# A change to a kernel

A Trainium2 kernel in raw Bass. Each change is traced through the code before it is run; then its result is given, and at the end why.

## The inputs

From the reference program:

~~~python
kernel_name = 'mk_conv_preact_d2_conv_nchw256_f6e5a5'
~~~

The reference program's inputs, by name, type and shape:

~~~text
x: float32 [1, 256, 96, 96]
L0_conv_Wq: float32 [256, 256]
L0_conv_bq: float32 [256]
L0_conv_Wk: float32 [256, 256]
L0_conv_bk: float32 [256]
L0_conv_Wv: float32 [256, 256]
L0_conv_bv: float32 [256]
L1_conv_Wc: float32 [256, 256]
L1_conv_bc: float32 [256]
L1_conv_Woff: float32 [4, 2, 256]
L1_conv_boff: float32 [4, 2]
L1_conv_Wwt: float32 [4, 256]
L1_conv_bwt: float32 [4]
~~~

## The kernel

This version passes the check below. Parts that the changes do not touch are left out, as marked.

~~~python
import itertools
from contextlib import ExitStack
import numpy as np
import concourse.bass as bass
from concourse import mybir
F32 = mybir.dt.float32
BF16 = mybir.dt.bfloat16
F32R = mybir.dt.float32r
U32 = mybir.dt.uint32
ALU = mybir.AluOpType
ACT = mybir.ActivationFunctionType
AX_X = mybir.AxisListType.X
ds = bass.ds
P = 128
C, H, W = 256, 96, 96
HW = H * W
CB = C // P
NT = HW // P
GROUPS = 32
PER_GROUP = C // GROUPS
EPS = 1e-5
# ... lines 22 to 26 left out
CHUNK = 512
NCH = HW // CHUNK
QCH = 768
NQ = HW // QCH
# ... lines 31 to 45 left out
    for _ in range(SPLITS):
# ... lines 47 to 52 left out
def shape_constants():
# ... lines 54 to 79 left out
    group = np.zeros((P, P), np.float32)
# ... lines 81 to 96 left out
def build(nc, x, WqT, bq, WvT, bv, WpT, bp, out):
    const = shape_constants()
    k_ = {n: nc.inline_tensor(a, name="const_" + n).ap() for n, a in const.items()}
    x_c = x.rearrange("a (t p) h w -> t p (a h w)", p=P)
    out_c = out.rearrange("a (t p) h w -> p (a t) (h w)", p=P)
    table = nc.dram_tensor("table", (HW + W, 2 * C), F32, kind="Internal").ap()
    with ExitStack() as ctx:
        def sb(name, shape, dt=F32):
            return ctx.enter_context(nc.sbuf_tensor(name, shape, dt))
        def sem(name):
            return ctx.enter_context(nc.semaphore(name))
        ps = ctx.enter_context(nc.psum_tensor("ps", [P, 8, CHUNK], F32))
        xs = sb("xs", [P, CB, HW])
        ident = sb("ident", [P, P])
        identb = sb("identb", [P, P], BF16)
        group = sb("group", [P, P])
        small = sb("small", [P, 256])
        wp = sb("wp", [P, CB, NPROJ])
        link_sem = sem("link_sem")
        linked = [0]
        def link(eng, ins):
            linked[0] += 1
            ins.then_inc(link_sem, 1)
            eng.wait_ge(link_sem, linked[0])
        def mark(ins):
            linked[0] += 1
            ins.then_inc(link_sem, 1)
            return linked[0]
        col = {}
        def column(name, n=1):
            if name not in col:
                col[name] = (sum(w for _, w in col.values()), n)
            a, w = col[name]
            return small[:, a:a + w]
        for nme in ("mean", "var", "rstd", "nmr", "mg", "mn", "sc", "bvp", "mean1", "var1", "rstd1", "nmr1"):
            column(nme, CB)
        for nme in ("d", "e", "std", "mx_", "ptp", "rp", "less_mn"):
            column(nme, CB)
        column("eps", 1)
        column("mv", 2 * CB)
        column("one", 1)
        column("eye3", 3)
        with ExitStack() as c0:
            def sb0(name, shape, dt=F32):
                return c0.enter_context(nc.sbuf_tensor(name, shape, dt))
            v = sb0("v", [P, CB, HW])
            pick_mask = sb0("pick_mask", [P, (3 * C + CHUNK) // 2])
# ... lines 144 to 146 left out
            wvs = sb0("wvs", [P, CB, C])
            bqs = sb0("bqs", [P, C], BF16)
            ones = sb0("ones", [P, P], BF16)
            with ExitStack() as c1:
# ... lines 151 to 153 left out
                wv = sb1("wv", [P, CB, C])
                stats = sb1("stats", [P, CB, NCH, 6])
                mxs = sb1("mxs", [P, CB, NQ])
                mns = sb1("mns", [P, CB, NQ])
                a_ring = [sb1(f"a_ring{i}", [P, QCH]) for i in range(2)]
                t_ring = [sb1(f"t_ring{i}", [P, QCH]) for i in range(2)]
                u_ring = [sb1(f"u_ring{i}", [P, QCH], BF16) for i in range(2)]
                bq_parts = sb1("bq_parts", [3, 3 * P])
                bq3 = sb1("bq3", [3, C])
# ... lines 163 to 170 stand in the diff
                bq_landed = sem("bq_landed")
                stats_done = sem("stats_done")
                mean_in = sem("mean_in")
# ... lines 174 to 180 stand in the diff
                bvp_out = sem("bvp_out")
                bvp_ready = sem("bvp_ready")
                abs_ready = sem("abs_ready")
                abs_free = sem("abs_free")
                minmax_done = sem("minmax_done")
                scale_ready = sem("scale_ready")
                a_seen = sem("a_seen")
                bias_step = sem("bias_step")
                u_ready = sem("u_ready")
                transposed = sem("transposed")
                qt_ready = sem("qt_ready")
                qt_free = sem("qt_free")
                v_psum = sem("v_psum")
                v_free = sem("v_free")
                cst_ready = sem("cst_ready")
# ... lines 196 to 217 stand in the diff
                        sp.dma_start(wp[:, :, :], WpT.rearrange("(t p) n -> p t n", p=P)).then_inc(bq_landed, 16)
                        sp.dma_start(pick, k_["pick"].bitcast(BF16)).then_inc(bq_landed, 16)
# ... lines 220 to 226 stand in the diff
                        V = nc.vector
                        V.memset(column("one"), 1.0).then_inc(cst_ready, 1)
                        V.memset(column("eps"), EPS).then_inc(cst_ready, 1)
# ... lines 230 to 267 stand in the diff
                                        .then_inc(minmax_done, 1)
                                    V.tensor_reduce(mns[:, t, ds(j * 2 + u, 1)], a_ring[u][:, :], AX_X, ALU.min) \
                                        .then_inc(abs_free, 1)
                            dve.wait_ge(minmax_done, NQ * (t + 1))
                            dve.wait_ge(abs_free, NQ * (t + 1))
                            one = slice(t, t + 1)
                            link(dve, V.tensor_reduce(column("mx_")[:, one], mxs[:, t, :], AX_X, ALU.max))
                            link(dve, V.tensor_reduce(column("mn")[:, one], mns[:, t, :], AX_X, ALU.min))
                            link(dve, V.tensor_tensor(column("ptp")[:, one], column("mx_")[:, one], column("mn")[:, one],
                                                      ALU.subtract))
                            link(dve, V.reciprocal(column("rp")[:, one], column("ptp")[:, one]))
                            link(dve, V.tensor_scalar(column("sc")[:, one], column("rp")[:, one],
                                                      LEVELS * (1 + 2.0 ** -22), None, ALU.mult))
                            link(dve, V.scalar_tensor_tensor(column("less_mn")[:, one], column("ptp")[:, one],
                                                             -(0.5 - 2.0 ** -16) / (LEVELS * (1 + 2.0 ** -22)),
                                                             column("mn")[:, one], ALU.mult, ALU.subtract))
                            dve.sem_inc(scale_ready, 1)
                        dve.sem_inc(u_ready, 2)
                        def rounded(n, u):
                            dve.wait_ge(abs_free, n + (CB * NQ + 1))
                            dve.wait_ge(transposed, n + 1)
                            V.tensor_scalar(u_ring[u][:, :], t_ring[u][:, :], ROUND, -ROUND,
                                            ALU.add, ALU.add).then_inc(u_ready, 1)
# ... lines 291 to 296 left out
                        with dve.Fori(1, CB * NQ // 2) as j:
                            for u in range(2):
                                q_out(j * 2 + (u - 2), u)
                                rounded(j * 2 + u, u)
                        for u in range(2):
                            q_out(CB * NQ - 2 + u, u)
                    @block.gpsimd
                    def _(pool):
                        G = nc.gpsimd
                        done = [0]
                        def chain(ins):
# ... lines 308 to 314 stand in the diff
                        chain(G.tensor_copy(bqp[1], bq_rest))
                        chain(G.tensor_tensor(bq_rest, bq_rest, bqp[1], ALU.subtract))
                        chain(G.tensor_copy(bqp[2], bq_rest))
                        for i in range(3):
                            o = bq_row if i else bq_sum
                            chain(G.tensor_scalar(o, bqp[i], column("eye3")[0:3, i:i + 1], 0.0, ALU.mult, ALU.add))
                            if i:
                                chain(G.tensor_tensor(bq_sum if i == 1 else bqs[0:3, :], bq_sum, bq_row, ALU.add))
                        for t in range(CB):
                            chain(G.tensor_scalar(wp[:, t, C:C + 2 * HEADS], wp[:, t, C:C + 2 * HEADS], W / (W - 1.0), 0.0, ALU.mult, ALU.add))
                        for t in range(CB):
                            pool.wait_ge(scale_ready, t + 1)
                            with pool.Fori(0, NQ // 2) as j:
                                for u in range(2):
                                    n = j * 2 + (t * NQ + u)
                                    pool.wait_ge(abs_ready, n + (CB * NQ + 1))
                                    pool.wait_ge(u_ready, n + 1)
                                    pool.sem_inc(a_seen, 1)
                                    nc.gpsimd.tensor_scalar(t_ring[u][:, :], a_ring[u][:, :], column("less_mn")[:, t:t + 1],
                                                            column("sc")[:, t:t + 1], ALU.add, ALU.mult).then_inc(abs_free, 1)
# ... lines 335 to 366 stand in the diff
                                act.wait_ge(abs_free, t * NQ + 2 * pair + u + CB * NQ + 1)
                                absolute(nxt[0], nxt[1], u)
                        for i in range(CB * FOURS):
# ... lines 370 to 389 stand in the diff
                                m = T.matmul(ps[:, 7, 4 + ob:5 + ob], wv[:, kb, ob * P:(ob + 1) * P],
                                             column("nmr")[:, kb:kb + 1], start=kb == 0, stop=kb == CB - 1)
                        m.then_inc(bvp_out, 1)
                        pe.wait_ge(wvs_ready, CB)
# ... lines 394 to 408 stand in the diff
                            for i in range(QT):
                                m = T.transpose(q_psum(u)[:, i * P:(i + 1) * P], u_ring[u][:, i * P:(i + 1) * P], identb[:, :])
                            m.then_inc(transposed, 1)
                        def v_quarter(n, chunk, i):
                            if i == 0:
                                pe.wait_ge(v_free, n + 2)
                            h, kb = i // 2, i % 2
                            m = T.matmul(ps[:, 4, h * (CHUNK // 2):(h + 1) * (CHUNK // 2)], wvs[:, kb, 0:P],
                                         xs[:, kb, ds(chunk * CHUNK + h * (CHUNK // 2), CHUNK // 2)], start=kb == 0, stop=kb == 1)
                            if i == 3:
                                m.then_inc(v_psum, 1)
                        def four_steps(t, j, last=False):
                            for i in range(4):
                                u = i % 2
                                n = j * 4 + (t * NQ + i)
                                if not (last and i == 3):
                                    turn(n + 1, 1 - u)
                                v_quarter(j + (PRE + t * FOURS), j + (PRE_CHUNKS + t * FOURS), i)
                                pe.wait_ge(qt_ready, n + 1)
                                for k in range(QT):
                                    m = T.matmul(coef_psum(t), ana[:, ds(j * (4 * QT) + (i * QT + k), 1), :]
                                                 .rearrange("p a n -> p (a n)"),
                                                 qt_ring[u][:, k, :], start=False, stop=False, skip_group_check=True)
                                m.then_inc(qt_free, 1)
                        def coef_psum(t):
                            return ps[:, 6, t * P:(t + 1) * P]
# ... lines 435 to 441 stand in the diff
                            with pe.Fori(0, FOURS - (t == CB - 1)) as j:
                                four_steps(t, j)
                            if t == CB - 1:
                                four_steps(t, FOURS - 1, last=True)
                            nothing(t, False)
            with ExitStack() as c3:
                SLOTS = 3
                stage_all = sb0("stage", [P, SLOTS, 4 * C])
                stage = [[stage_all[:, i, h * 2 * C:(h + 1) * 2 * C].rearrange("p (a c) -> p a c", a=2) for h in range(2)]
                         for i in range(SLOTS)]
                stats = sb0("stats1", [P, CB, NCH, 6])
# ... lines 453 to 456 left out
                ROUNDS = NCH // 3
                TPC = CHUNK // P
                LAG = 4
                def chunk_of(n):
                    return n % 3 * ROUNDS + n // 3
                def columns(n):
                    return slice(chunk_of(n) * CHUNK, (chunk_of(n) + 1) * CHUNK)
                with ExitStack() as c2:
# ... lines 465 to 468 left out
                    syn_ring = [sb2(f"syn_ring{i}", [STACK, CHUNK], F32R) for i in range(2)]
                    sq_ring = [sb2(f"sq_ring{i}", [P, CHUNK]) for i in range(2)]
                    coef = sb2("coef", [STACK, C])
                    s2_ring = [[sb2(f"s2_ring{i}{c}", [P, CHUNK]) for c in range(CB)] for i in range(2)]
# ... lines 473 to 492 left out
                mask_ready = sem("mask_ready")
                mask_psum = sem("mask_psum")
                y_ready = sem("y_ready")
                x1_ready = sem("x1_ready")
                stats1_done = sem("stats1_done")
                x1_turned = sem("x1_turned")
                stage_ready = sem("stage_ready")
# ... lines 500 to 507 stand in the diff
                def spread_banks(n):
                    return (6, 7) if n < NCH - LAG else ((0, 1), (2, 3), (4, 5), (0, 1))[n - (NCH - LAG)]
                def sb3(name, shape, dt=F32):
                    return c3.enter_context(nc.sbuf_tensor(name, shape, dt))
                QUAD = 4 * C
                FLOWS = slice(C, C + 2 * HEADS)
                HEADS_COLS = slice(C, NPROJ)
# ... lines 515 to 520 left out
                HALF = 5
                TURNS = []
                for t in range(NT + 1):
                    rest = [(t - 1, n) for n in range(HALF, ND[(t - 1) % 2])] if t > 0 else []
                    first = [(t, n) for n in range(HALF)] if t < NT else []
                    both = itertools.zip_longest(rest, first)
                    TURNS.append([a for two in both for a in two if a is not None])
                PLACE = {a: i for i, a in enumerate(itertools.chain(*TURNS))}
# ... lines 529 to 532 left out
                GROUP_OF = [g for g, n in enumerate(SIZES) for _ in range(n)]
# ... lines 534 to 541 left out
                bias = sb3("bias", [P, C])
# ... lines 543 to 559 left out
                places = [v_flat[:, i * QUAD:(i + 1) * QUAD] for i in range(CB * HW // QUAD)]
# ... lines 561 to 629 left out
                with nc.Block(no_gpsimd_drain=True) as block:
                    @block.sync
                    def _(sp):
                        sp.dma_start(sel[:, :, :], k_["sel"]).then_inc(sel_landed, 16)
                        sp.dma_start(bias_row[:, :], bp.rearrange("(a n) -> a n", a=1).broadcast_to([P, NPROJ])).then_inc(grid_landed, 16)
                        sp.dma_start(grid[:, :, :], k_["grid"]).then_inc(grid_landed, 16)
                        sp.wait_ge(zeros_ready, 1)
                        sp.dma_start(table[0:W, 0:C], zeros).then_inc(edges_stored, 16)
                        sp.dma_start(table[HW:HW + W, C:2 * C], zeros).then_inc(edges_stored, 16)
                        def store(n):
                            u = n % SLOTS
                            for h in range(2):
                                sp.wait_ge(stage_ready, 2 * n + h + 1)
# ... lines 643 to 649 left out
                        for p in range(LAST):
                            sp.wait_ge(out_ready, p + 1)
                            sp.dma_start(out_c[:, :, p * 2 * P:(p + 1) * 2 * P], xs[:, :, p * 2 * P:(p + 1) * 2 * P]) \
                                .then_inc(written[p // DONE_PAIRS], 16)
                        for i in range(2):
                            sp.wait_ge(out_ready, LAST + 1 + i)
                            here = slice((NT - 2 + i) * P, (NT - 1 + i) * P)
                            sp.dma_start(out_c[:, :, here], xs[:, :, here]).then_inc(written[LAST // DONE_PAIRS], 16)
                        for i in range(DONE_GROUPS):
                            sp.wait_ge(written[i], 16 * (DONE_PAIRS + (i == LAST // DONE_PAIRS)))
                    @block.gpsimd
                    def _(pool):
                        def synthesis(n):
                            nc.gpsimd.dma_start(syn_ring[n % 2][:, :], k_["syn"][:, columns(n)]).then_inc(syn_landed[n % 2], 16)
# ... lines 664 to 673 left out
                        for n in range(NCH + LAG):
# ... lines 675 to 680 left out
                            here = columns(n - LAG)
# ... lines 682 to 685 left out
                        for u in range(len(stored)):
                            pool.wait_ge(stored[u], 64 * (NCH // len(stored)))
# ... lines 688 to 704 left out
                    def _(dve):
# ... lines 706 to 713 left out
                        def square_sums(n):
                            for cb in range(CB):
# ... lines 716 to 718 left out
                                V.tensor_tensor(s2_ring[n % 2][cb][:, :], sq_ring[cb][:, :], ps[:, 2 * cb + 1, :],
                                                ALU.add).then_inc(s2_ready, 1)
# ... lines 721 to 745 left out
                        def product(n):
# ... lines 747 to 750 left out
                            V.scalar_tensor_tensor(v[:, :, columns(n)], ps[:, a:a + 2, :], 1.0, v[:, :, columns(n)],
                                                   ALU.add, ALU.mult).then_inc(y_ready, 1)
                        def stat(n):
                            for cb in range(CB):
                                dve.wait_ge(x1_ready, 2 * n + cb + 1)
                                V.bn_stats(stats[:, cb, n, :], xs[:, cb, columns(n)]).then_inc(stats1_done, 1)
# ... lines 757 to 774 left out
                        for t in range(CB):
                            dve.wait_ge(x1_ready, 2 * (NCH - 1) + t + 1)
                            V.bn_stats(stats[:, t, NCH - 1, :], xs[:, t, columns(NCH - 1)]).then_inc(stats1_done, 1)
                            dve.wait_ge(stats1_done, 2 * (NCH - 1) + t + 1)
# ... lines 779 to 783 left out
                        mv = column("mv").rearrange("p (t k) -> p k t", k=2)
                        link(dve, V.tensor_tensor(column("d"), mv[:, 0, :], ps[:, 0, 0:2], ALU.subtract))
                        link(dve, V.tensor_tensor(column("mean"), column("d"), column("d"), ALU.mult))
                        V.tensor_tensor(column("e"), column("mean"), mv[:, 1, :], ALU.add).then_inc(var1_in, 1)
                        link(dve, V.tensor_scalar(column("mg"), ps[:, 0, 0:2], -1.0, None, ALU.mult))
                        for t in range(CB):
                            V.tensor_scalar(first_x[:, t, :], xs[:, t, 0:P], column("mg")[:, t:t + 1], None,
                                            ALU.add).then_inc(first_ready, 1)
                        dve.wait_ge(std1_out, 1)
                        link(dve, V.reciprocal(column("rstd1"), column("std")))
                        V.tensor_tensor(wps[:, :, HEADS_COLS], wp[:, :, HEADS_COLS],
                                        column("rstd1")[:, :, None].broadcast_to([P, CB, NFLOW]), ALU.mult).then_inc(wps_ready, 1)
                        dve.wait_ge(wide_ready, 1)
                        for t in range(CB):
                            V.tensor_scalar(mg_wide[:, t, :], ones_row[:, :], column("mg")[:, t:t + 1], None,
                                            ALU.mult).then_inc(wide_ready, 1)
# ... lines 800 to 802 left out
                        def locate(g):
# ... lines 804 to 807 left out
                            V.tensor_tensor(pos[:, r, :], both, grid[:, t0:t0 + n, :], ALU.add).then_inc(flow_taken, 1)
# ... lines 809 to 812 left out
                            dve.wait_ge(link_sem, below)
                            rounded = mark(V.tensor_scalar(base[:, r, :], low[:, r, :], W - 2.0, ROUND, ALU.min, ALU.add))
                            dve.wait_ge(link_sem, beyond)
                            outside = mark(V.scalar_tensor_tensor(far[:, r, :], at, -1.0, far[:, r, :], ALU.is_lt, ALU.add))
                            dve.wait_ge(link_sem, rounded)
# ... lines 818 to 820 left out
                            dve.wait_ge(link_sem, outside)
                            link(dve, V.scalar_tensor_tensor(row[:, r, :], pairs_of(far[:, r, :], 0), SKIP, row[:, r, :],
                                                             ALU.mult, ALU.add))
                            V.scalar_tensor_tensor(index[:, t0:t0 + n, :], pairs_of(far[:, r, :], 1), SKIP, row[:, r, :],
                                                   ALU.mult, ALU.add).then_inc(index_ready, 1)
                            V.tensor_tensor(off[:, r, :], low[:, r, :], at, ALU.subtract).then_inc(off_ready, 1)
# ... lines 827 to 833 left out
                        def weigh(g):
# ... lines 835 to 842 left out
                            for i in range(2):
                                ins = V.tensor_tensor(wy[:, i, r, :], pairs_of(tent[:, i, r, :], 1), expo[:, r, :], ALU.mult)
                            link(dve, ins)
                            for i in range(2):
                                for j in range(2):
                                    ins = V.tensor_tensor(weights[:, t0:t0 + n, :, 2 * i + j], pairs_of(tent[:, i, r, :], 0),
                                                          wy[:, j, r, :], ALU.mult)
                            link(dve, ins)
                            V.tensor_reduce(wsum[:, t0:t0 + n], weights[:, t0:t0 + n, :, :].rearrange("p t k q -> p t (k q)"),
                                            AX_X, ALU.add).then_inc(weights_ready, 1)
# ... lines 853 to 863 left out
                        for t in range(CB):
                            V.tensor_scalar(wps[:, t, 0:C], wp[:, t, 0:C], column("rstd1")[:, t:t + 1], None,
                                            ALU.mult).then_inc(wps_ready, 1)
                        weigh(1)
                        dve.wait_ge(bias_out, 2)
                        V.tensor_copy(bias[:, :], ps[:, 3, 0:C]).then_inc(bias_ready, 1)
# ... lines 870 to 873 left out
                        def add(t, n):
# ... lines 875 to 885 left out
                            if n == 0:
                                if p >= 1:
                                    dve.wait_ge(added, added_by(t - 2, ND[i] - 1))
                                V.tensor_scalar(to, corner, weight, None, ALU.mult).then_inc(added, 1)
                            else:
                                dve.wait_ge(added, added_by(t, n - 1))
                                V.scalar_tensor_tensor(to, corner, weight, ps[:, DVE_SUM, i * C:(i + 1) * C],
                                                       ALU.mult, ALU.add).then_inc(added, 1)
# ... lines 894 to 899 left out
                        def result(p):
                            dve.wait_ge(projected, p + 1)
                            here = xs[:, :, p * 2 * P:(p + 1) * 2 * P]
                            V.tensor_tensor(here, ps[:, PROJECT[p % 2], :].rearrange("p (c n) -> p c n", c=CB), here,
                                            ALU.add).then_inc(out_ready, 1)
# ... lines 905 to 925 left out
                        for i in range(2):
                            dve.wait_ge(projected, LAST + 1 + i)
                            here = xs[:, :, (NT - 2 + i) * P:(NT - 1 + i) * P]
                            V.tensor_tensor(here, ps[:, LAST_PROJECT[i], 0:2 * P].rearrange("p (c n) -> p c n", c=CB), here,
                                            ALU.add).then_inc(out_ready, 1)
                    @block.scalar
                    def _(act):
                        S = nc.scalar
                        def v_out(i):
                            chunk, bank = LATE_V[i]
                            act.wait_ge(late_v_psum, i + 1)
                            S.activation(v[:, 1, chunk * CHUNK:(chunk + 1) * CHUNK], ps[:, bank, :], ACT.Identity,
                                         bias=column("bvp")[:, 1:2]).then_inc(late_v_out, 1)
# ... lines 939 to 945 left out
                        def root(n, cb):
                            act.wait_ge(s2_ready, 2 * n + cb + 1)
                            S.activation(s2_ring[n % 2][cb][:, :], s2_ring[n % 2][cb][:, :], ACT.Sqrt).then_inc(root_ready, 1)
# ... lines 949 to 952 left out
                        def leave(n, h):
# ... lines 954 to 956 left out
                            S.copy(stage[n % SLOTS][h].rearrange("p a c -> p (a c)"), ps[:, 6 + h, :]).then_inc(stage_ready, 1)
# ... lines 958 to 983 left out
                        S.activation(column("std"), ps[:, 3, 0:2], ACT.Sqrt, bias=column("eps")).then_inc(std1_out, 1)
                        def tents(g):
# ... lines 986 to 989 left out
                            S.activation(tent[:, 0, r, :], off[:, r, :], ACT.Abs).then_inc(dist_ready, 1)
                            S.activation(tent[:, 1, r, :], off[:, r, :], ACT.Abs, bias=column("one")).then_inc(dist_ready, 1)
                            act.wait_ge(expo_in, g + 1)
                            S.activation(expo[:, r, :], expo[:, r, :], ACT.Exp).then_inc(expo_out, 1)
# ... lines 994 to 1004 left out
                        def diag_sums(t):
                            if t >= DIAGS:
                                act.wait_ge(projected, (t - DIAGS) // 2 + 1)
                            S.activation(diag_sum[t % DIAGS], ident[:, :], ACT.Copy, scale=wsum[:, t:t + 1]).then_inc(sum_ready, 1)
                        def keep(p):
# ... lines 1010 to 1012 left out
                            S.copy(sample[p % 2].rearrange("p c n -> p (c n)"), ps[:, TURNED[p % 2], :]).then_inc(sample_ready, 1)
# ... lines 1014 to 1035 left out
                    def _(pe):
                        T = nc.tensor
                        def v_unit(i):
                            chunk, bank = LATE_V[i]
                            if i >= 2:
                                pe.wait_ge(late_v_out, i - 1)
                            for kb in range(CB):
                                m = T.matmul(ps[:, bank, :], wvs[:, kb, P:2 * P], xs[:, kb, chunk * CHUNK:(chunk + 1) * CHUNK],
                                             start=kb == 0, stop=kb == CB - 1)
                            m.then_inc(late_v_psum, 1)
                        def parts(n):
                            pe.wait_ge(syn_landed[n % 2], 16 * (n // 2 + 1))
                            for cb in range(CB):
                                if n >= 1:
                                    pe.wait_ge(s2_ready, 2 * (n - 1) + cb + 1)
                                for i in range(2):
                                    m = T.matmul(ps[:, 2 * cb + i, :], stack[:, i, cb * P:(cb + 1) * P], syn_ring[n % 2][:, :],
                                                 start=True, stop=True)
                                m.then_inc(parts_ready, 1)
                        def queries(n, h):
# ... lines 1056 to 1058 left out
                            for i in range(2 * h, 2 * h + 2):
                                o = ps[:, 4 + h, (i % 2) * C:(i % 2 + 1) * C]
                                T.matmul(o, ones[:, :], bqs[:, :], start=True, stop=False)
                                for kb in range(CB):
                                    m = T.matmul(o, s2_ring[n % 2][kb][:, i * P:(i + 1) * P], wq[:, kb, :], start=False,
                                                 stop=kb == CB - 1)
                            m.then_inc(q_ready, 1)
                        def mask_turn(r):
                            pe.wait_ge(m_ready, r + 1)
                            o = ps[0:SPLITS * BLOCKS, 5, 0:CHUNK // 2].bitcast(BF16)
                            for i in range(TPC):
                                m = T.transpose(o[:, i * P:(i + 1) * P], m_p[:, i, :, :].rearrange("p s b -> p (s b)"), identb[:, :])
                            m.then_inc(m_turned, 1)
                        def spread(n):
                            pe.wait_ge(mask_ready, n // 3 + 1)
                            if n >= NCH - LAG:
                                pe.wait_ge(s2_ready, 2 * NCH)
                                if n == NCH - 1:
                                    pe.wait_ge(y_ready, NCH - LAG + 1)
# ... lines 1078 to 1083 left out
                            for cb in range(CB):
                                m = T.matmul(ps[:, spread_banks(n)[cb], :], pick[:, n % 3, cb * P:(cb + 1) * P], mask,
                                             start=True, stop=True)
                            m.then_inc(mask_psum, 1)
                        def turn(n):
                            pe.wait_ge(x1_ready, 2 * n + 2)
                            if n + 1 < NCH - LAG:
                                pe.wait_ge(y_ready, n + 2)
                            for h in range(2):
                                if n >= NCH - LAG - 1:
                                    pe.wait_ge(stage_ready, 2 * (n - 1) + h + 1)
                                for a in range(2):
                                    for cb in range(CB):
                                        at = chunk_of(n) * CHUNK + (2 * h + a) * P
# ... lines 1098 to 1112 stand in the diff
                                parts(n + 1)
                            if n >= LAG:
                                spread(n - LAG)
                            elif n < len(STEP_V):
                                v_unit(len(EARLY_V) + n)
                            queries(n, 0)
                            if n >= 3 and n % 3 == 0:
                                mask_turn(n // 3 - 1)
# ... lines 1121 to 1125 left out
                        spread(NCH - LAG)
                        turn(NCH - LAG - 1)
                        mask_turn(ROUNDS - 1)
                        for n in range(NCH - LAG + 1, NCH):
                            spread(n)
                        for n in range(NCH - LAG, NCH):
                            turn(n)
                        pe.wait_ge(mean1_in, CB)
                        T.matmul(ps[:, 0, 0:2], group[:, :], column("mv").rearrange("p (t k) -> p k t", k=2)[:, 0, :],
                                 start=True, stop=True).then_inc(mean1_out, 1)
                        pe.wait_ge(var1_in, 1)
                        T.matmul(ps[:, 3, 0:2], group[:, :], column("e"), start=True, stop=True).then_inc(var1_out, 1)
                        def flows(t):
                            g = GROUP_OF[t]
                            i = t - FIRST[g]
                            if i == 0 and g >= UP_FRONT:
                                if g == UP_FRONT:
                                    pe.wait_ge(stage_ready, 2 * NCH)
                                else:
                                    pe.wait_ge(flow_taken, g)
                            for kb in range(CB):
                                m = T.matmul(ps[:, flow_bank(g), i * NFLOW:(i + 1) * NFLOW], xs[:, kb, t * P:(t + 1) * P],
                                             wps[:, kb, C:NPROJ], start=kb == 0, stop=kb == CB - 1)
                            m.then_inc(flow_psum, 1)
                        def broadcast_bias(cols, bank, row):
                            o = ps[:, bank, cols]
                            for kb in range(CB):
                                m = T.matmul(o, mg_wide[:, kb, :], wps[:, kb, cols], start=kb == 0, stop=kb == CB - 1 and not row)
                            if row:
                                m = T.matmul(o, ones_row[0:1, :], bias_row[0:1, cols], start=False, stop=True)
# ... lines 1156 to 1158 left out
                        for kb in range(CB):
                            m = T.matmul(ps[:, flow_bank(0), 0:NFLOW], first_x[:, kb, :], wps[:, kb, HEADS_COLS], start=kb == 0,
                                         stop=kb == CB - 1)
# ... lines 1162 to 1164 left out
                        pe.wait_ge(x1_ready, 2 * NCH)
# ... lines 1166 to 1269 left out
~~~

## The check

Each version is built for the chip and then run in the instruction-level simulator with its race detector on. The run must end, and the outputs must be finite and agree with the reference within bounds. A version can fail by a data race, a semaphore race, a deadlock, NaN or inf, wrong values, a read of memory that it has not written, or a refusal by the build. The simulator fills memory that was never written with NaN and refuses most reads of bytes that still belong to an earlier tile.

## Change 1, to the kernel above

~~~diff
--- before.py
+++ after.py
@@ -163,8 +163,8 @@
                 bq_rest, bq_sum, bq_row = (t_ring[1][0:3, i * C:(i + 1) * C] for i in range(3))
                 bqp = [bq_parts[:, i * P:(i + 1) * P].bitcast(BF16) for i in range(3)]
                 qt_ring = [sb1(f"qt_ring{i}", [P, QT, P], BF16) for i in range(2)]
-                PIECES = 6
-                x_landed = [[sem(f"x_landed{t}{i}") for i in range(PIECES)] for t in range(CB)]
+                PIECES = [[3] * 6, [3] * 5 + [2, 1]]
+                x_landed = [[sem(f"x_landed{t}{i}") for i in range(len(PIECES[t]))] for t in range(CB)]
                 w_landed = sem("w_landed")
                 ana_landed = sem("ana_landed")
                 c_landed = sem("c_landed")
@@ -174,7 +174,6 @@
                 mean_out = sem("mean_out")
                 var_in = sem("var_in")
                 var_out = sem("var_out")
-                std_in = sem("std_in")
                 std_out = sem("std_out")
                 norm_ready = sem("norm_ready")
                 wvs_ready = sem("wvs_ready")
@@ -196,22 +195,24 @@
                 def q_psum(slot):
                     return ps[:, 2 * slot, 0:QCH // 2].bitcast(BF16)
                 PRE_CHUNKS = NQ
-                PRE = CB * PRE_CHUNKS
+                AHEAD = 6
+                EXTRA = 2
+                PRE = CB * PRE_CHUNKS + EXTRA
                 FOURS = NQ // 4
                 assert NCH - PRE_CHUNKS == CB * FOURS
                 with nc.Block(no_gpsimd_drain=True) as block:
                     @block.sync
                     def _(sp):
-                        n = HW // PIECES
                         for t in range(CB):
-                            for i in range(PIECES):
-                                sp.dma_start(xs[:, t, i * n:(i + 1) * n], x_c[t][:, i * n:(i + 1) * n]) \
-                                    .then_inc(x_landed[t][i], 16)
-                                if t == 0 and i == 0:
-                                    sp.dma_start(group[:, :], k_["group"]).then_inc(c_landed, 16)
-                                    sp.dma_start(ident[:, :], k_["ident"]).then_inc(c_landed, 16)
-                        sp.dma_start(wv[:, :, :], WvT.rearrange("(t p) n -> p t n", p=P)).then_inc(w_landed, 16)
-                        sp.dma_start(column("bvp"), bv).then_inc(w_landed, 16)
+                            first = 0
+                            for i, n in enumerate(PIECES[t]):
+                                here = slice(first * CHUNK, (first + n) * CHUNK)
+                                sp.dma_start(xs[:, t, here], x_c[t][:, here]).then_inc(x_landed[t][i], 16)
+                                first += n
+                            if t == 0:
+                                sp.dma_start(group[:, :], k_["group"]).then_inc(c_landed, 16)
+                                sp.dma_start(wv[:, :, :], WvT.rearrange("(t p) n -> p t n", p=P)).then_inc(w_landed, 16)
+                                sp.dma_start(column("bvp"), bv).then_inc(w_landed, 16)
                         sp.dma_start(ana[:, :, :], k_["ana"].bitcast(BF16)).then_inc(ana_landed, 16)
                         sp.dma_start(identb[:, :], k_["identb"].bitcast(BF16)).then_inc(bq_landed, 16)
                         sp.dma_start(wq[:, :, :], WqT.rearrange("(t p) n -> p t n", p=P)).then_inc(bq_landed, 16)
@@ -220,7 +221,8 @@
                         for r in range(3):
                             sp.dma_start(bq3[r:r + 1, :], bq.rearrange("(a n) -> a n", a=1)).then_inc(bq_landed, 16)
                         sp.dma_start(column("eye3")[0:3, :], k_["ident"][0:3, 0:3]).then_inc(bq_landed, 16)
-                        sp.wait_ge(bq_landed, 16 * 8)
+                        sp.dma_start(ident[:, :], k_["ident"]).then_inc(bq_landed, 16)
+                        sp.wait_ge(bq_landed, 16 * 9)
                         sp.wait_ge(ana_landed, 16)
                     @block.vector
                     def _(dve):
@@ -230,38 +232,59 @@
                         V.memset(ones[:, :], 1.0).then_inc(cst_ready, 1)
                         V.memset(bqs[:, :], 0.0).then_inc(cst_ready, 1)
                         V.memset(mask, 0.0).then_inc(cst_ready, 1)
-                        per = NCH // PIECES
-                        for t in range(CB):
-                            for i in range(PIECES):
+                        def chunk_stats(t):
+                            j = 0
+                            for i, n in enumerate(PIECES[t]):
                                 dve.wait_ge(x_landed[t][i], 16)
-                                for j in range(i * per, (i + 1) * per):
+                                for _ in range(n):
                                     V.bn_stats(stats[:, t, j, :], xs[:, t, j * CHUNK:(j + 1) * CHUNK]).then_inc(stats_done, 1)
-                        dve.wait_ge(stats_done, NCH * CB)
-                        for t in range(CB):
+                                    j += 1
+                                    yield
+                        def greatest(n):
+                            dve.wait_ge(abs_ready, n + 1)
+                            V.tensor_reduce(mxs[:, 0, n:n + 1], a_ring[n][:, :], AX_X, ALU.max).then_inc(minmax_done, 1)
+                        def least(n):
+                            V.tensor_reduce(mns[:, 0, n:n + 1], a_ring[n][:, :], AX_X, ALU.min).then_inc(abs_free, 1)
+                        def normalise(t):
+                            dve.wait_ge(stats_done, NCH * (t + 1))
+                            mean, var = (column("mv")[:, 2 * t + i:2 * t + i + 1] for i in range(2))
+                            mg, d, e, nmr, rstd, std, sq = (column(n)[:, t:t + 1] for n in ("mg", "d", "e", "nmr", "rstd", "std", "mean"))
                             V.bn_aggr(column("mv")[:, 2 * t:2 * t + 2],
                                       stats[:, t, :, :].rearrange("p a b -> p (a b)")).then_inc(mean_in, 1)
-                        dve.wait_ge(mean_in, CB)
-                        dve.wait_ge(mean_out, 1)
-                        mv = column("mv").rearrange("p (t k) -> p k t", k=2)
-                        link(dve, V.tensor_copy(column("mg"), ps[:, 7, 0:2]))
-                        link(dve, V.tensor_tensor(column("d"), mv[:, 0, :], column("mg"), ALU.subtract))
-                        link(dve, V.tensor_tensor(column("mean"), column("d"), column("d"), ALU.mult))
-                        V.tensor_tensor(column("e"), column("mean"), mv[:, 1, :], ALU.add).then_inc(var_in, 1)
-                        dve.wait_ge(var_out, 1)
-                        V.tensor_scalar(column("var"), ps[:, 7, 2:4], EPS, None, ALU.add).then_inc(std_in, 1)
-                        dve.wait_ge(std_out, 1)
-                        link(dve, V.reciprocal(column("rstd"), column("std")))
-                        V.scalar_tensor_tensor(column("nmr"), column("mg"), -1.0, column("rstd"), ALU.mult, ALU.mult) \
-                            .then_inc(norm_ready, 1)
-                        dve.wait_ge(w_landed, 32)
-                        for t in range(CB):
-                            V.tensor_scalar(wvs[:, t, :], wv[:, t, :], column("rstd")[:, t:t + 1], None,
-                                            ALU.mult).then_inc(wvs_ready, 1)
-                        dve.wait_ge(norm_ready, 1)
+                            dve.wait_ge(mean_in, t + 1)
+                            yield
+                            dve.wait_ge(mean_out, t + 1)
+                            link(dve, V.tensor_tensor(d, mean, ps[:, 7, t:t + 1], ALU.subtract))
+                            link(dve, V.tensor_tensor(sq, d, d, ALU.mult))
+                            V.tensor_tensor(e, sq, var, ALU.add).then_inc(var_in, 1)
+                            link(dve, V.tensor_copy(mg, ps[:, 7, t:t + 1]))
+                            yield
+                            dve.wait_ge(std_out, t + 1)
+                            link(dve, V.reciprocal(rstd, std))
+                            V.scalar_tensor_tensor(nmr, mg, -1.0, rstd, ALU.mult, ALU.mult).then_inc(norm_ready, 1)
+                            if t == 0:
+                                dve.wait_ge(w_landed, 32)
+                            V.tensor_scalar(wvs[:, t, :], wv[:, t, :], rstd, None, ALU.mult).then_inc(wvs_ready, 1)
+                            yield
+                        for _ in chunk_stats(0):
+                            pass
+                        first_norm = normalise(0)
+                        for j, _ in enumerate(chunk_stats(1)):
+                            if j in (0, 2, 5):
+                                next(first_norm)
+                        second_norm = normalise(1)
+                        next(second_norm)
+                        greatest(0)
+                        next(second_norm)
+                        least(0)
+                        next(second_norm)
+                        greatest(1)
+                        dve.wait_ge(norm_ready, CB)
                         dve.wait_ge(bvp_out, 1)
                         V.tensor_tensor(column("bvp"), column("bvp"), ps[:, 7, 4:6], ALU.add).then_inc(bvp_ready, 1)
+                        least(1)
                         for t in range(CB):
-                            with dve.Fori(0, NQ // 2) as j:
+                            with dve.Fori(t == 0, NQ // 2) as j:
                                 for u in range(2):
                                     dve.wait_ge(abs_ready, j * 2 + (t * NQ + u + 1))
                                     V.tensor_reduce(mxs[:, t, ds(j * 2 + u, 1)], a_ring[u][:, :], AX_X, ALU.max) \
@@ -308,7 +331,7 @@
                             done[0] += 1
                             ins.then_inc(bias_step, 1)
                             pool.wait_ge(bias_step, done[0])
-                        pool.wait_ge(bq_landed, 16 * 8)
+                        pool.wait_ge(bq_landed, 16 * 9)
                         pool.wait_ge(cst_ready, 5)
                         chain(G.tensor_copy(bqp[0], bq3[:, :]))
                         chain(G.tensor_tensor(bq_rest, bq3[:, :], bqp[0], ALU.subtract))
@@ -335,32 +358,44 @@
                     @block.scalar
                     def _(act):
                         S = nc.scalar
-                        act.wait_ge(std_in, 1)
-                        S.activation(column("std"), column("var"), ACT.Sqrt).then_inc(std_out, 1)
+                        def deviation(t):
+                            act.wait_ge(var_out, t + 1)
+                            S.activation(column("std")[:, t:t + 1], ps[:, 7, 2 + t:3 + t], ACT.Sqrt, bias=column("eps")) \
+                                .then_inc(std_out, 1)
                         def absolute(t, j, u):
                             S.activation(a_ring[u][:, :], xs[:, t, ds(j * (2 * QCH) + u * QCH, QCH)], ACT.Abs,
                                          scale=column("rstd")[:, t:t + 1], bias=column("nmr")[:, t:t + 1]).then_inc(abs_ready, 1)
-                        def v_out(n, chunk, ob, slot):
+                        def v_out(n, chunk, ob, bank):
                             act.wait_ge(v_psum, n + 1)
-                            S.activation(v[:, ob, ds(chunk * CHUNK, CHUNK)], ps[:, 4 + slot, :], ACT.Identity,
+                            S.activation(v[:, ob, ds(chunk * CHUNK, CHUNK)], ps[:, bank, :], ACT.Identity,
                                          bias=column("bvp")[:, ob:ob + 1]).then_inc(v_free, 1)
                         half = NQ // 2
+                        act.wait_ge(cst_ready, 5)
+                        deviation(0)
                         act.wait_ge(norm_ready, 1)
                         absolute(0, 0, 0)
                         absolute(0, 0, 1)
+                        deviation(1)
+                        act.wait_ge(norm_ready, CB)
                         act.wait_ge(bvp_ready, 1)
+                        for n in range(AHEAD):
+                            act.wait_ge(abs_free, n + 1)
+                            absolute(0, n // 2 + 1, n % 2)
+                            v_out(n, n // 2, n % 2, n)
                         for t in range(CB):
-                            with act.Fori(0, half - 1) as j:
+                            with act.Fori(0 if t else AHEAD // 2, half - 1) as j:
                                 for u in range(2):
                                     n = j * 2 + (t * NQ + u)
                                     act.wait_ge(abs_free, n + 1)
                                     absolute(t, j + 1, u)
-                                    v_out(n, j + t * half, u, u)
+                                    v_out(n, j + t * half, u, 4 + u)
                             for u in range(2):
                                 n = (t + 1) * NQ - 2 + u
                                 act.wait_ge(abs_free, n + 1)
                                 absolute((t + 1) % CB, 0, u)
-                                v_out(n, n // 2, u, u)
+                                v_out(n, n // 2, u, 4 + u)
+                        for i in range(EXTRA):
+                            v_out(CB * PRE_CHUNKS + i, PRE_CHUNKS + i, 1, 4 + i)
                         def two_steps(t, pair):
                             nxt = (t, pair + 1) if pair + 1 < half else (t + 1, 0)
                             for u in range(2):
@@ -370,20 +405,36 @@
                             t, j = i // FOURS, i % FOURS
                             two_steps(t, 2 * j)
                             if i > 0:
-                                v_out(PRE + i - 1, PRE_CHUNKS + i - 1, 0, 0)
+                                v_out(PRE + i - 1, PRE_CHUNKS + i - 1, 0, 4)
                             if i < CB * FOURS - 1:
                                 two_steps(t, 2 * j + 1)
-                        v_out(PRE + CB * FOURS - 1, NCH - 1, 0, 0)
+                        v_out(PRE + CB * FOURS - 1, NCH - 1, 0, 4)
                     @block.tensor
                     def _(pe):
                         T = nc.tensor
-                        pe.wait_ge(c_landed, 32)
-                        pe.wait_ge(mean_in, CB)
-                        T.matmul(ps[:, 7, 0:2], group[:, :], column("mv").rearrange("p (t k) -> p k t", k=2)[:, 0, :],
-                                 start=True, stop=True).then_inc(mean_out, 1)
-                        pe.wait_ge(var_in, 1)
-                        T.matmul(ps[:, 7, 2:4], group[:, :], column("e"), start=True, stop=True).then_inc(var_out, 1)
-                        pe.wait_ge(norm_ready, 1)
+                        pe.wait_ge(c_landed, 16)
+                        def group_sums(t):
+                            pe.wait_ge(mean_in, t + 1)
+                            T.matmul(ps[:, 7, t:t + 1], group[:, :], column("mv")[:, 2 * t:2 * t + 1],
+                                     start=True, stop=True).then_inc(mean_out, 1)
+                            pe.wait_ge(var_in, t + 1)
+                            T.matmul(ps[:, 7, 2 + t:3 + t], group[:, :], column("e")[:, t:t + 1],
+                                     start=True, stop=True).then_inc(var_out, 1)
+                        def v_half(n, chunk, ob, bank, kb):
+                            m = T.matmul(ps[:, bank, :], wvs[:, kb, ob * P:(ob + 1) * P], xs[:, kb, ds(chunk * CHUNK, CHUNK)],
+                                         start=kb == 0, stop=kb == CB - 1)
+                            if kb == CB - 1:
+                                m.then_inc(v_psum, 1)
+                        def v_unit(n, chunk, ob):
+                            pe.wait_ge(v_free, n + 1)
+                            for kb in range(CB):
+                                v_half(n, chunk, ob, 4 + ob, kb)
+                        group_sums(0)
+                        pe.wait_ge(wvs_ready, 1)
+                        for n in range(AHEAD):
+                            v_half(n, n // 2, n % 2, n, 0)
+                        group_sums(1)
+                        pe.wait_ge(norm_ready, CB)
                         pe.wait_ge(w_landed, 32)
                         for ob in range(CB):
                             for kb in range(CB):
@@ -394,15 +445,16 @@
                         pe.sem_inc(v_free, 2)
                         pe.sem_inc(transposed, 2)
                         pe.sem_inc(qt_free, 2)
-                        def v_unit(n, chunk, ob):
+                        for n in range(AHEAD):
+                            v_half(n, n // 2, n % 2, n, 1)
+                        with pe.Fori(AHEAD // 2, PRE_CHUNKS) as j:
+                            for u in range(2):
+                                v_unit(j * 2 + u, j, u)
+                        for i in range(EXTRA):
+                            n = CB * PRE_CHUNKS + i
                             pe.wait_ge(v_free, n + 1)
                             for kb in range(CB):
-                                m = T.matmul(ps[:, 4 + ob, :], wvs[:, kb, ob * P:(ob + 1) * P],
-                                             xs[:, kb, ds(chunk * CHUNK, CHUNK)], start=kb == 0, stop=kb == CB - 1)
-                            m.then_inc(v_psum, 1)
-                        with pe.Fori(0, PRE // 2) as j:
-                            for u in range(2):
-                                v_unit(j * 2 + u, j, u)
+                                v_half(n, PRE_CHUNKS + i, 1, 4 + i, kb)
                         pe.wait_ge(ana_landed, 16)
                         def turn(n, u):
                             pe.wait_ge(u_ready, n + 3)
@@ -435,7 +487,7 @@
                         def nothing(t, start):
                             T.matmul(coef_psum(t), mask[:, 0:P], mask[:, 0:P], start=start, stop=not start, skip_group_check=True)
                         pe.wait_ge(cst_ready, 5)
-                        pe.wait_ge(bq_landed, 16 * 8)
+                        pe.wait_ge(bq_landed, 16 * 9)
                         turn(0, 0)
                         for t in range(CB):
                             nothing(t, True)
@@ -500,8 +552,8 @@
                 zeros_ready = sem("zeros_ready")
                 stored = [sem(f"stored{i}") for i in range(SLOTS)]
                 edges_stored = sem("edges_stored")
-                EARLY_V = [(12, 5), (13, 7)]
-                STEP_V = [(14, 6), (15, 7), (16, 6), (17, 7)]
+                EARLY_V = [(14, 5), (15, 7)]
+                STEP_V = [(16, 6), (17, 7)]
                 LATE_V = EARLY_V + STEP_V
                 def late_v_of(n):
                     return max(0, chunk_of(n) - LATE_V[0][0] + 1)
@@ -1098,15 +1150,15 @@
                                         m = T.transpose(ps[:, 6 + h, a * C + cb * P:a * C + (cb + 1) * P],
                                                         xs[:, cb, at:at + P], ident[:, :])
                                 m.then_inc(x1_turned, 1)
-                        v_unit(0)
                         pe.wait_ge(sel_landed, 16)
                         pe.wait_ge(coef_ready, 1)
                         for i in range(2):
                             m = T.matmul(ps[0:STACK, 4, i * C:(i + 1) * C], sel[:, i, :], coef[:, :], start=True, stop=True)
                         m.then_inc(summed, 1)
-                        v_unit(1)
+                        v_unit(0)
                         pe.wait_ge(stack_ready, 1)
                         parts(0)
+                        v_unit(1)
                         pe.wait_ge(late_v_out, 1)
                         for n in range(NCH):
                             if n + 1 < NCH:
~~~

### Trace

1. Hunks in order.
- `PIECES` becomes per-block chunk counts; `x_landed` gets 6 and 7 semaphores.
- `std_in` is removed.
- `AHEAD = 6`, `EXTRA = 2`, `PRE = 26`. SP loads reordered: `c_landed` counts only `group`; `wv`, `bvp` load after block 0.
- `ident` moves to `bq_landed`; the wait becomes `16 * 9`.
- DVE: `normalise(t)` per block, using bank 7 column t; `greatest`/`least` for n = 0, 1; the t = 0 `Fori` starts at `t == 0`.
- Pool waits `16 * 9`.
- ACT: `deviation(t)` reads `ps[:, 7, 2+t]`; `v_out` takes a bank; AHEAD and EXTRA trips.
- PE: `group_sums(t)`, `v_half` into banks 0..5, EXTRA units in banks 4, 5; wait `16 * 9`.
- `EARLY_V`, `STEP_V` lose chunks 12, 13; second-block `v_unit(0)`, `v_unit(1)` move later.

2. Loads. Both lists sum to 18 = NCH. `bq_landed`: identb, wq, wp, pick, three bq3 rows, eye3, ident = 9, matching all three waits. `c_landed` 16 and `w_landed` 32 are full counts. `ident` is read in the second block only, after SP's wait on 144.

3. Bank 7, block 0. The Trainium skill, "PSUM — Partial Sum Buffer", states that any two engines on one bank and quadrant at once collide, reads against reads included. Sequence: PE mean matmul increments `mean_out`; DVE waits it, reads `ps[:, 7, 0:1]` for `d` under `link`, computes `e` with `.then_inc(var_in, 1)`, then issues `link(dve, V.tensor_copy(mg, ps[:, 7, t:t + 1]))`. PE does `pe.wait_ge(var_in, t + 1)` and writes `ps[:, 7, 2:3]`. In the passing code the `mg` copy came first and was linked before `var_in`. Now it follows the increment. Does anything hold the var matmul until the copy finishes? PE waits only `var_in`; it never waits `link_sem`. Does anything hold the copy until the matmul finishes? DVE no longer waits `var_out` at all. So a DVE read of bank 7 column 0 and a PE write of bank 7 column 2, both over 128 partitions, are released by the same event with no semaphore between them. The bytes differ, the bank is the same. This is an unordered bank pair on every schedule, and it repeats for t = 1 (columns 1 and 3).

4. ACT on bank 7. `deviation(0)` waits `var_out >= 1` and reads column 2. Against the DVE `mg` copy of column 0: the chain var_in, matmul, var_out starts before the copy, so this read-read pair is also unordered. Against the next PE write, mean matmul for t = 1: it waits `mean_in >= 2`, issued by DVE after `dve.wait_ge(std_out, 1)`, which closes it. The `bvp` matmuls at columns 4, 5 wait `norm_ready >= 2`, after `std_out >= 2` and the linked copy; DVE's read waits `bvp_out`. Those are ordered.

5. Deadlock among the early stages. DVE: `next(first_norm)` at j = 0 aggregates, j = 2 waits `mean_out` 1, j = 5 waits `std_out` 1 and gives `norm_ready` 1, `wvs_ready` 1. ACT then runs `absolute(0,0,0)`, `absolute(0,0,1)`, then `deviation(1)`. DVE `greatest(0)` needs `abs_ready` 1, available. `mean_out` 2 needs PE past the six halves, which need `wvs_ready` 1. `std_out` 2 follows `var_in` 2. `greatest(1)` needs `abs_ready` 2. `bvp_out` needs `norm_ready` 2. No cycle appears.

6. `stats_done` thresholds. `normalise(0)` waits 18 after one block-1 `bn_stats` has been issued, so 19 increments are in flight. Could the 19th stand in for the 18th? All come from DVE, whose queue the PSUM page calls strict FIFO with increments firing on completion; the 19th also sits behind `x_landed[1][0]`. A detector complaint here is unlikely, though completion order for DVE is not stated outright.

7. Same-engine hazards on DVE. `sq` and `d` are linked. `e` is read by PE after `var_in`. `rstd` is linked before `nmr` and `wvs`. `mg` is linked before `nmr`. `mean`/`var` follow `dve.wait_ge(mean_in, t + 1)`. `least(n)` reads `a_ring[n]` after `greatest(n)` waited `abs_ready`. `abs_free` is incremented by `least` and `minmax_done` by `greatest`; the ring is freed by the later reduce, as in the loop form. Counts: 2 plus 5 × 2 trips = 12 = NQ for t = 0, matching `NQ * (t + 1)`. `Fori(t == 0, ...)` passes a Python bool as start; its handling by the builder is not printed.

8. `a_ring` turns on ACT. AHEAD trip n = 0 waits `abs_free` 1, writes j = 1, u = 0 (piece 2); n = 5 waits 6, writes j = 3, u = 1 (piece 7). The loop starts at j = 3: n = 6, `absolute(0, 4, 0)`, piece 8. At n = 10, `absolute(1, 0, 0)` reads `rstd[:, 1]`, covered by `act.wait_ge(norm_ready, CB)`. `eps` is covered by `cst_ready` 5. `xs[:, 0]` had landed through the statistics chain.

9. AHEAD accumulation. Banks 0..5 each hold one group: `start=True` at kb 0, accumulated at kb 1 after `wvs_ready >= 2`. The intervening `start=True` matmuls hit bank 7 only, so the written-bits survive. `v_psum` reaches 1..6 and `v_out(n, n // 2, n % 2, n)` reads bank n. First `v_unit`: n = 6, bank 4, waits `v_free >= 7`; with the preset 2 that is five `v_out`s, n = 0..4, and n = 4 read bank 4. n = 7, bank 5, waits 8, covering n = 5. Both reuse points are held.

10. EXTRA and later. n = 24 waits `v_free` 25, 23 outs, including n = 22 in bank 4; n = 25 waits 26, including n = 23 in bank 5. They fill `v[:, 1]` chunks 12, 13; `LATE_V` covers 14..17. `v_quarter` first n = 26 waits 28, all 26 outs; ACT waits `v_psum` 27. `q_psum` banks 0 and 2 are first written by `turn(0, 0)` after PE waited `v_free` 26, so the AHEAD reads are done. Counts agree.

11. Second block. `v_unit(0)` writes bank 5, `v_unit(1)` bank 7, each before their `v_out`; `v_unit(2)` at n = 0 waits `late_v_out` 1, bank 6; n = 1 waits 2, bank 7, covering `v_out(1)`. `late_v_of` follows `LATE_V[0][0]` = 14. `coef` is read out of bank 6 in omitted lines, as is the placement of the ACT `v_out` calls; these are not judged.

12. Weighing. Values, counts and liveness trace clean in the printed lines. The fault met first is in step 3: the `mg` copy from bank 7 is issued after `var_in`, while PE writes `ps[:, 7, 2 + t:3 + t]` on that same increment, with ACT's read of step 4 following unordered too. It exists on every schedule and comes early, in block 0. The bytes are disjoint, so a pass remains possible if the detector tracks bytes only. The forecast is a PSUM bank conflict reported as a data race.

Verdict before the run: it fails with a data race (chance of passing: 30 in 100).

### Result

The version failed with a data race.

~~~text
PsumBankConflict: PSUM bank conflict (core 0): PE WRITE(ps) and the earlier DVE READ(ps) both use PSUM bank 7, partitions 0-31, and nothing orders them: the earlier instruction is DVE instruction #31 and engine PE is only synchronized with DVE instructions through #30.
Prior Instruction I-124 : DVE TensorCopy out=[dt.float32@small_set+8:[[256, 128], [1, 1]]] in=[dt.float32@ps_set+3584:[[4096, 128], [1, 1]]]  update:S[link_sem]++1
Current Instruction I-612 :  PE Matmult wait:S[var_in]>=1 out=[dt.float32@ps_set+3586:[[4096, 128], [1, 1]]] in=[dt.float32@small_set+26:[[256, 128], [1, 1]], dt.float32@group_set:[[128, 128], [1, 128]]] start_tensor_calc=True stop_tensor_calc=True tile_size=(128, 128) tile_position=(0, 0)  update:S[var_out]++1
~~~

## Trying a fix

Step 3 found this fault. DVE instruction #31, I-124, is the `mg` copy from bank 7. PE's I-612, the `var_out` matmul, waits only `var_in` and so knows DVE through #30, the `e` add. The linked copy has to precede that add.

~~~diff
--- before.py
+++ after.py
@@ -257,6 +257,6 @@
                             link(dve, V.tensor_tensor(d, mean, ps[:, 7, t:t + 1], ALU.subtract))
                             link(dve, V.tensor_tensor(sq, d, d, ALU.mult))
+                            link(dve, V.tensor_copy(mg, ps[:, 7, t:t + 1]))
                             V.tensor_tensor(e, sq, var, ALU.add).then_inc(var_in, 1)
-                            link(dve, V.tensor_copy(mg, ps[:, 7, t:t + 1]))
                             yield
                             dve.wait_ge(std_out, t + 1)
~~~

Both DVE reads of bank 7 are now linked before `var_in`, so the PE write follows them for each t, and ACT's read behind `var_out` follows them too. No count or space total changes. What remains is a fault that this early stop hid: the `stats_done` wait beside a nineteenth increment, or the moved `v_unit` calls against left-out ACT lines. The printed counts agree, so a pass is likely. Chance of passing: 83 in 100.

The patched version passed the check.

The pass confirms that the reordered copy clears the reported conflict and that the waits and counts the forecast doubted are accepted; the patched version was not run on a chip. It cures the fault and leaves the rest of the change in place. "Has to precede that add" is too strong: the linked copy placed after `dve.wait_ge(std_out, t + 1)` would also be ordered. No other place needs mending.

## Why change 1 failed

The deciding rule is from the Trainium skill, "PSUM — Partial Sum Buffer": two engines on one bank and quadrant at once collide, even at disjoint columns. Before the change, `link` made DVE wait for the copy before it issued the instruction that raises `var_in`, so PE's wait covered the copy as well. A chip is exposed too: where the two accesses overlap, it raises `PSUM_COLLISION` and the reader can get wrong data (not run).

The trace in hindsight. Step 3 decided it, though its "released by the same event" is inexact: `var_in` releases the PE write, while the copy waits for no event of its own and is issued behind the `e` add. One detail of step 10 is wrong, though its conclusion holds: `turn(0, 0)` writes `q_psum(0)`, bank 0 alone, and bank 2 is first written by the later `turn(1, 1)`. The result settles step 12's doubt: for two engines in PSUM, as PE and DVE here, the detector goes by the bank, so disjoint bytes do not help. The unordered pair of step 4, ACT's `deviation` read against the copy, is absent from the patched version, where `var_in` and `var_out` follow the copy. That version keeps the `stats_done` wait of step 6 and `Fori(t == 0, ...)` of step 7, so the checker accepts both. Step 6 weighed DVE completion order without settling it; step 11 left the omitted lines unjudged and said so.

To carry over. When a PSUM read is moved past the instruction that increments a semaphore releasing PE, check whether PE's next matmul writes the same bank and quadrant, even at other columns; the read must be ordered before PE's write, for example by completing before the releasing increment or by an increment of its own that PE waits for, or ordered after it, for example by waiting until that write has completed.
